# Modulated transformer block with causal attention and a routed mixture of experts

A Trainium2 kernel in raw Bass, and a series of changes to it. Each change is traced through the code, then its result is given.

The kernel runs four phases in turn: `prepare` normalises, modulates and projects the tokens, `attend` computes causal attention, `project` adds the residual and scores the experts, and `experts` runs the mixture. In `attend` each compute engine works through one shared list of events, in a loop over pairs of heads. The tensor engine forms the scores in `S` and `ST`, the weighted sums in `O` and their transpose, with the row groups added up, in `M`; the scalar engine applies `Exp` into the ring `prob`, the vector engine takes row maxima and divides by the row sums, and gpsimd prepares the negated maxima. Within a phase the engines are ordered by semaphores: a producer raises one with `then_inc`, and for most of those in `attend` the consumer's `Ledger` counts the expected increments and waits for them. Buffers such as `od`, `rl` and `prob` are rings that are indexed by block or unit number.

## The inputs

The reference program's inputs, by name, type and shape:

~~~text
L0_attn_x: float32 [1, 4096, 256]
L0_attn_Wq: float32 [16, 16]
L0_attn_Wk: float32 [16, 16]
L0_attn_Wv: float32 [16, 16]
L0_attn_Wu: float32 [256, 256]
L0_attn_bu: float32 [256]
L0_ffn_gate_w: float32 [16, 256]
L0_ffn_gate_bias: float32 [16]
L0_ffn_Wg: float32 [16, 128, 256]
L0_ffn_Wu: float32 [16, 128, 256]
L0_ffn_Wd: float32 [16, 256, 128]
L0_ffn_Ws_g: float32 [256, 256]
L0_ffn_Ws_u: float32 [256, 256]
L0_ffn_Ws_d: float32 [256, 256]
L0_c: float32 [1, 256]
L0_wmod: float32 [256, 1536]
~~~

## The kernel

This version passes the check below. Parts that the changes do not touch are left out, as marked.

~~~python
from contextlib import ExitStack
import concourse.bass as bass
from concourse import mybir
F32 = mybir.dt.float32
F32R = mybir.dt.float32r
BF16 = mybir.dt.bfloat16
ALU = mybir.AluOpType
ACT = mybir.ActivationFunctionType
AX_X = mybir.AxisListType.X
P = 128
T = 4096
D = 256
H = 16
C = D // H
NS = D // P
NT = T // P
BW = 512
NB = T // BW
TPB = BW // P
EPS = 1e-5
MASKED = -1e30
FLOOR = 0.25
HPAD = H + 1
QPARTS = (0, 0, 0, 1, 1, 2)
KPARTS = (0, 1, 2, 0, 1, 0)
ROWS = C * len(QPARTS)
SROWS = ROWS + 2
E = 16
TOPK = 4
NG = 4
TG = 2
RSCALE = 2.5
I = 128
U = E + 2
WU = 2 * NS * I + D
LEAD = 5
SW = 1
S_SLOTS = 3
ST_SLOTS = 3
M_SLOTS = 4
def prepare(nc, t, d):
    with ExitStack() as ctx:
        def sb(name, shape, dt):
            return ctx.enter_context(nc.sbuf_tensor(name, shape, dt))
        def sem(name):
            return ctx.enter_context(nc.semaphore(name))
        QKR = 4
# ... lines 48 to 67 left out
        tp = [ctx.enter_context(nc.psum_tensor(f"tp{i}", [P, BW], F32)) for i in range(2)]
        qk = [ctx.enter_context(nc.psum_tensor(f"qk{i}", [P, BW], F32)) for i in range(QKR)]
        modp = ctx.enter_context(nc.psum_tensor("modp", [P, BW], F32))
# ... lines 71 to 79 left out
        GT = NT // 4
        chunks = [(b, s, w) for b in range(NB) for s in range(NS) for w in range(2)]
        with nc.Block() as block:
            @block.sync
            def _(sp):
                xv = d["x"].rearrange("a (n p) c -> p (a n) c", p=P)
                sp.dma_start(ccol[:, :], d["c"].rearrange("a (s p) -> p (a s)", p=P),
                             allow_slow_non_contiguous=True).then_inc(s_c, 16)
                sp.dma_start(wmod[:, :, :], d["wmod"].rearrange("(s p) n -> p s n", p=P)).then_inc(s_wm, 16)
                for g in range(4):
                    sp.dma_start(t["x"][:, g * GT:(g + 1) * GT, :], xv[:, g * GT:(g + 1) * GT, :]).then_inc(s_x[g], 16)
                sp.wait_ge(s_const, 1)
                for which in ("qs", "ks"):
                    for k in range(3):
                        sp.dma_start(d[which][k, D:HPAD * C, :], t["qst"][0][0:C, :]).then_inc(s_zero, 16)
                for c, (b, s, w) in enumerate(chunks):
                    sp.wait_ge(s_p3, c + 1)
                    dst = d["ks" if w else "qs"][:, s * P:(s + 1) * P, b * BW:(b + 1) * BW]
                    sp.dma_start(dst.rearrange("k p n -> p k n"), parts[:, c % QKR, :, :]).then_inc(s_store[c % QKR], 16)
                for i in range(QKR):
                    sp.wait_ge(s_store[i], 16 * len(chunks) // QKR)
                sp.wait_ge(s_zero, 96)
            @block.gpsimd
            def _(pool):
                n = [0]
                def link(ins):
                    n[0] += 1
                    ins.then_inc(s_pool, 1)
                    pool.wait_ge(s_pool, n[0])
# ... lines 109 to 116 left out
                link(pool.affine_select(out=onb[:, :, :], in_=onb[:, :, :], compare_op=ALU.is_ge, fill=0.0,
                                        base=C - 1, pattern=[[C, P // C], [0, C]], channel_multiplier=-1))
                link(pool.memset(ones1[:, :], 1.0))
                link(pool.memset(t["maskq"][:, :], 0.0))
                link(pool.affine_select(out=t["maskq"][:, :], in_=t["maskq"][:, :], compare_op=ALU.is_ge,
                                        fill=MASKED, base=0, pattern=[[-1, P]], channel_multiplier=1))
                link(pool.memset(t["maskk"][:, :], 0.0))
                link(pool.affine_select(out=t["maskk"][:, :], in_=t["maskk"][:, :], compare_op=ALU.is_ge,
                                        fill=MASKED, base=0, pattern=[[1, P]], channel_multiplier=-1))
                link(pool.memset(t["v"][:, :, D:HPAD * C], 0.0))
                for i in range(2):
                    link(pool.memset(t["vpad"][i][:, :, C:32], 0.0))
                    link(pool.memset(t["vpad"][i][:, :, C:C + 1], 1.0))
                    link(pool.memset(t["kst"][i][ROWS:P, :], 1.0))
                    link(pool.memset(t["qst"][i][ROWS:P, :], 0.0))
                pool.memset(half[:, :], -0.5).then_inc(s_const, 1)
                pool.wait_ge(s_const, 2)
                def power(g):
                    pool.wait_ge(s_ve, g + 1)
                    c0, c1 = g * GT, (g + 1) * GT
                    pool.tensor_tensor(rstd[:, c0:c1], ve[:, c0:c1], half[:, c0:c1], ALU.pow).then_inc(s_rstd, 1)
                power(0)
                power(1)
# ... lines 140 to 147 left out
            def _(dve):
                n = [0]
                def link(ins):
                    n[0] += 1
                    ins.then_inc(s_dve, 1)
                    dve.wait_ge(s_dve, n[0])
                dve.wait_ge(s_const, 2)
                link(dve.tensor_copy(t["identb"][:, :], t["identf"][:, :]))
                link(dve.tensor_tensor(t["sel"][:, :], t["identf"][:, 0:32], t["identf"][:, 32:64], ALU.add))
                link(dve.tensor_tensor(t["sel"][:, :], t["sel"][:, :], t["identf"][:, 64:96], ALU.add))
                link(dve.tensor_tensor(t["sel"][:, :], t["sel"][:, :], t["identf"][:, 96:128], ALU.add))
                dve.wait_ge(s_wr, 16 * 3 * P // C)
                scale = float(D) ** -0.25
                for w in range(3):
                    ins = dve.scalar_tensor_tensor(
                        out=wbd[:, w, :].rearrange("p (h o) -> p h o", o=C), in0=onb[:, :, :],
                        scalar=scale if w < 2 else 1.0, in1=wrep[:, w, :].unsqueeze(1).broadcast_to([P, P // C, C]),
                        op0=ALU.mult, op1=ALU.mult)
                ins.then_inc(s_wbd, 1)
                def modulation():
                    dve.wait_ge(s_modp, 1)
                    link(dve.tensor_copy(t["mod"][:, :], modp[:, 0:12]))
                    for j in (1, 4):
                        dve.tensor_scalar(t["mod"][:, 2 * j:2 * j + 2], t["mod"][:, 2 * j:2 * j + 2],
                                          1.0, None, ALU.add).then_inc(s_mod, 1)
                def gates():
                    floor_gate(t["mod"][:, 10:12], gbt)
# ... lines 175 to 187 left out
                def statistics(g):
# ... lines 189 to 196 left out
                    dve.tensor_scalar(ve[:, ts[0]:ts[-1] + 1], mv[:, ts[0]:ts[-1] + 1, 1], EPS, None,
                                      ALU.add).then_inc(s_ve, 1)
                def normalised(b):
                    dve.wait_ge(s_rstd, b // 2 + 1)
                    if b >= 2:
                        dve.wait_ge(s_tp, NS * (b - 1))
                    for i in range(TPB * b, TPB * (b + 1)):
                        dve.tensor_scalar(xn[:, b % 2, i % TPB, :], t["x"][:, i, :], mv[:, i, 0:1], rstd[:, i:i + 1],
                                          ALU.subtract, ALU.mult).then_inc(s_xn, 1)
# ... lines 206 to 227 left out
            def _(act):
                for w, name in enumerate(("WqT", "WkT", "WvT")):
                    for h in range(P // C):
                        act.dma_start(wrep[h * C:(h + 1) * C, w, :], d[name]).then_inc(s_wr, 16)
                act.dma_start(burow[:, :], d["bu"].rearrange("(a n) -> a n", a=1)).then_inc(s_bu, 16)
                act.wait_ge(s_c, 16)
                act.activation(scol[:, :], ccol[:, :], ACT.Silu).then_inc(s_silu, 1)
                act.wait_ge(s_mod, 2)
                def modulated(b):
                    for s in range(NS):
                        act.wait_ge(s_tp, NS * b + s + 1)
                        act.activation(hT[:, b, s, :], tp[s][:, :], ACT.Identity,
                                       scale=t["mod"][:, 2 + s:3 + s], bias=t["mod"][:, s:s + 1]).then_inc(s_hT, 1)
                def part2(c):
                    i = c % QKR
                    act.wait_ge(s_r, c + 1)
                    act.activation(parts[:, i, 1, :], rest[:, i, :], ACT.Copy).then_inc(s_p2, 1)
                modulated(0)
                for c, (b, s, w) in enumerate(chunks):
                    i = c % QKR
                    if c % 4 == 0 and b + 1 < NB:
                        modulated(b + 1)
                    act.wait_ge(s_qk, c + 1)
                    if c >= QKR:
                        act.wait_ge(s_store[i], 16 * (c // QKR))
                    act.activation(parts[:, i, 0, :], qk[i][:, :], ACT.Copy).then_inc(s_p1, 1)
                    if c >= 1:
                        part2(c - 1)
                part2(len(chunks) - 1)
            @block.tensor
            def _(pe):
# ... lines 259 to 270 left out
                def turn(b):
                    pe.wait_ge(s_xn, TPB * (b + 1))
                    for s in range(NS):
                        if b:
                            pe.wait_ge(s_hT, NS * (b - 1) + s + 1)
                        for i in range(TPB):
                            ins = pe.transpose(tp[s][:, i * P:(i + 1) * P],
                                               xn[:, b % 2, i, s * P:(s + 1) * P], t["identf"][:, :])
                        ins.then_inc(s_tp, 1)
                turn(0)
                for c, (b, s, w) in enumerate(chunks):
# ... lines 282 to 285 left out
                    if c >= QKR:
                        pe.wait_ge(s_r, c - QKR + 1)
                    pe.matmul(qk[c % QKR][:, :], wbd[:, w, :], hT[:, b, s, :],
                              start=True, stop=True).then_inc(s_qk, 1)
                pe.wait_ge(s_mod, 3)
                pe.matmul(modp[:, :], ones1[:, :], grow[:, :], start=True, stop=True).then_inc(s_bc, 1)
PV_LAG, YO_LAG, MT_LAG = 6, 5, 9
UNITS = [(slot, j, k) for slot in (0, 1) for j in range(NB) for k in range(TPB * (j + 1))]
NU = len(UNITS)
WRAP = 12
def tile_jobs(slot, j):
    jobs = []
    for r in range(TPB):
# ... lines 299 to 302 left out
def schedule():
# ... lines 304 to 328 left out
    for s in range(NU + WRAP):
# ... lines 330 to 335 left out
        later = [(at, e) for at, e in later if at != s]
        slot, j, k = UNITS[s % NU]
        early = [e for _, e in later if k == 0 and e == ("MT", (slot, j))]
        events += early
        later = [(at, e) for at, e in later if e not in early]
        events.append(("ST", (s, slot, j, k)))
        if k == TPB * NB - 1:
            later.append((s + 3, ("FREE", slot)))
        if k == 3 and j == 3:
            later.append((s + 1, ("V", 1 - slot)))
        if s >= WRAP and (s - WRAP) % (NU // 4) == 0:
            events.append(("X", (s - WRAP) // (NU // 4)))
        g = s - PV_LAG
# ... lines 349 to 359 left out
class Ledger:
    def __init__(self, eng, sems):
        self.eng, self.sems = eng, sems
        self.n, self.seen, self.base = {}, {}, {}
    def raised(self, name, by=1):
        self.n[name] = self.n.get(name, 0) + by
        return self.n[name]
    def wait(self, name, mark=None):
        mark = self.n.get(name, 0) if mark is None else mark
        if mark > self.seen.get(name, 0):
            self.seen[name] = mark
            self.eng.wait_ge(self.sems[name], mark - self.base.get(name, 0))
    def settle(self):
        self.eng.drain()
# ... lines 374 to 380 left out
def attend(nc, t, d):
    with ExitStack() as ctx:
        def sb(name, shape, dt):
            return ctx.enter_context(nc.sbuf_tensor(name, shape, dt))
        NP = 8
        prob = sb("prob", [P, NP, BW], F32)
        mx = sb("mx", [P, M_SLOTS, TPB, NB // SW], F32)
        mq = sb("mq", [P, M_SLOTS, TPB], F32)
        nm = sb("nm", [P, M_SLOTS, TPB], F32)
        mt = sb("mt", [P, M_SLOTS, TPB, 2], BF16)
        od = sb("od", [P, 2, BW], F32)
        rl = sb("rl", [P, 2, TPB], F32)
        tok = sb("tok", [1, 2], F32)
        S = [ctx.enter_context(nc.psum_tensor(f"S{i}", [P, SW * BW], F32)) for i in range(S_SLOTS)]
        ST = [ctx.enter_context(nc.psum_tensor(f"ST{i}", [P, BW], F32)) for i in range(ST_SLOTS)]
        O = ctx.enter_context(nc.psum_tensor("O", [P, BW], F32))
        M = ctx.enter_context(nc.psum_tensor("M", [P, BW], F32))
        names = ("s_full", "s_read", "s_last_read", "st_full", "exp_done", "pv_done", "od_done", "m_full",
                 "m_split", "mt_full", "m_copied", "y_full", "y_done", "v_full", "dve_chain", "pool_chain",
                 "heads_free", "stack0", "stack1", "y_chain")
        q = {n: ctx.enter_context(nc.semaphore("at_" + n)) for n in names}
        s_vp, s_vc = ctx.enter_context(nc.semaphore("vp_full")), ctx.enter_context(nc.semaphore("v_copied"))
        qst, kst, vpad = t["qst"], t["kst"], t["vpad"]
        prologue, turn = schedule()
        def run(eng, section, over=()):
            def part(events, h):
                section(events, led, h)
                for name in over:
                    led.wait(name)
                led.settle()
            led = Ledger(eng, q)
            part(prologue, 0)
            before = led.ahead()
            with eng.Fori(0, H // 2) as pair:
                part(turn, pair * 2)
            after = led.ahead()
            assert all(after[k] == before.get(k, 0) for k in after), (before, after)
        LOADED = 16 * (len(QPARTS) + len(KPARTS))
# ... lines 419 to 424 left out
        with nc.Block() as block:
            @block.sync
            def _(sp):
                load(sp, 0, 0)
                sp.sem_inc(q["heads_free"], 1)
                with sp.Fori(0, H // 2) as pair:
                    h = pair * 2
                    for n, slot in enumerate((1, 0)):
                        sp.wait_ge(q["heads_free"], n + 1)
                        load(sp, slot, h + 1 + n)
                    sp.drain()
                    sp.nop().then_inc(q["heads_free"], -2)
            @block.tensor
            def _(pe):
                read = []
                mrow = {}
                def section(events, led, _):
                    if not read:
                        led.raised("stack0", LOADED)
                        led.wait("stack0")
                    for kind, e in events:
                        if kind == "S":
                            n, (slot, j, r, c, k0, k1), last = e
                            if read and j == 0 and r == 0:
                                led.raised(f"stack{slot}", LOADED)
                                led.wait(f"stack{slot}")
                            if n >= S_SLOTS:
                                led.wait(*read[n - S_SLOTS])
                            src = "s_last_read" if last else "s_read"
                            read.append((src, led.raised(src)))
                            qc = (TPB * j + r) * P
                            for a in range(k0, k1, BW):
# ... lines 457 to 460 left out
                                if diag:
                                    ins = pe.matmul(S[n % S_SLOTS][:, b - P - k0:b - k0], t["identb"][:, :],
                                                    t["maskq"][:, :], start=False, stop=True)
                            ins.then_inc(q["s_full"], 1)
                        elif kind == "VP":
                            if e >= ST_SLOTS:
                                pe.wait_ge(s_vc, e - ST_SLOTS + 1)
                            for i in range(2):
                                n = 2 * e + i
# ... lines 470 to 474 left out
                        elif kind == "MT":
                            slot, j = e
                            led.raised("mt_full")
                            led.wait("mt_full")
                            led.wait("m_copied")
                            led.wait("y_done")
                            for i in range(TPB):
                                ins = pe.matmul(M[ROWS:SROWS, i * P:(i + 1) * P], mt[:, j % M_SLOTS, i, :],
# ... lines 483 to 485 left out
                        elif kind == "ST":
                            s, slot, j, k = e
                            if k == 0:
                                led.wait("m_copied", mrow[(slot, j)])
                            if s == 0:
                                pe.wait_ge(s_vc, NT // 2)
                            led.wait("exp_done", s - ST_SLOTS + 1)
                            c0 = max(0, k - TPB * j) * P
                            diag = k >= TPB * j
                            q0 = j * BW
                            ins = pe.matmul(ST[s % ST_SLOTS][:, c0:BW], kst[slot][0:SROWS, k * P:(k + 1) * P],
                                            qst[slot][0:SROWS, q0 + c0:q0 + BW], start=True, stop=not diag)
                            if diag:
                                ins = pe.matmul(ST[s % ST_SLOTS][:, c0:c0 + P], t["identb"][:, :],
                                                t["maskk"][:, :], start=False, stop=True)
                            ins.then_inc(q["st_full"], 1)
                            led.raised("exp_done")
                        elif kind == "PV":
                            g, slot, j, G = e
                            if G == 0:
                                led.wait("od_done")
                                if j == 0:
                                    led.raised("v_full")
                                    led.wait("v_full")
                            led.wait("exp_done", TPB * (g + 1))
                            for r in range(TPB):
                                k = TPB * G + r
                                c0 = r * P if G == j else 0
                                row = 32 * r if j else 0
                                ins = pe.matmul(O[row:row + 32, c0:BW], vpad[slot][:, k, :],
                                                prob[:, (TPB * g + r) % NP, c0:BW],
                                                start=(G == 0 if j else r == 0),
                                                stop=(G == j if j else r == 3), tile_position=(0, row),
                                                skip_group_check=True)
                            ins.then_inc(q["pv_done"], 1)
                            if G == j:
                                led.raised("od_done")
                        elif kind == "YO":
                            slot, j = e
                            led.wait("od_done")
                            led.wait("m_copied")
                            led.wait("y_done")
                            rows = P if j else 32
                            for i in range(TPB):
                                ins = pe.matmul(M[:, 32 * i:32 * i + 32], od[0:rows, j % 2, i * P:(i + 1) * P],
                                                t["sel"][0:rows, :], start=True, stop=True)
                            ins.then_inc(q["y_full"], 1)
                            led.raised("y_done")
                run(pe, section, over=("m_copied", "y_done"))
            @block.scalar
            def _(act):
                def vcopy(slot, head):
                    act.activation(vpad[slot][:, :, 0:C], t["v"][:, :, bass.ds(head * C, C)],
                                   ACT.Copy).then_inc(q["v_full"], 1)
                def section(events, led, h):
                    for kind, e in events:
                        if kind == "VP":
                            act.wait_ge(s_vp, e + 1)
                            act.activation(t["v"][:, 2 * e:2 * e + 2, 0:D],
                                           ST[e % ST_SLOTS][:, :].rearrange("p (a n) -> p a n", a=2),
                                           ACT.Copy).then_inc(s_vc, 1)
                        elif kind == "MT":
                            slot, j = e
                            led.raised("m_split")
                            led.wait("m_split")
                            act.activation(qst[slot][ROWS:SROWS, j * BW:(j + 1) * BW], M[ROWS:SROWS, :],
                                           ACT.Copy).then_inc(q["m_copied"], 1)
                        elif kind == "ST":
                            s, slot, j, k = e
                            led.raised("st_full")
                            led.wait("st_full")
                            if s % TPB == 0:
                                led.wait("pv_done", (s - NP) // TPB + 1)
                            c0 = max(0, k - TPB * j) * P
                            act.activation(prob[:, s % NP, c0:BW], ST[s % ST_SLOTS][:, c0:BW],
                                           ACT.Exp).then_inc(q["exp_done"], 1)
                        elif kind == "PV":
                            led.raised("pv_done")
                        elif kind == "OD":
                            slot, j = e
                            led.wait("pv_done")
                            rows = P if j else 32
                            act.activation(od[0:rows, j % 2, :], O[0:rows, :], ACT.Copy).then_inc(q["od_done"], 1)
                        elif kind == "V":
                            if events is prologue:
                                act.wait_ge(s_vc, NT // 2)
                                vcopy(0, 0)
                            else:
                                vcopy(e, h + (1 if e else 2))
                        elif kind == "FREE":
                            act.activation(tok[:, 0:1], t["mod"][0:1, 0:1], ACT.Copy).then_inc(q["heads_free"], 1)
                run(act, section)
            @block.vector
            def _(dve):
                def section(events, led, h):
                    for kind, e in events:
                        if kind == "S":
                            n, (slot, j, r, c, k0, k1), last = e
                            led.raised("s_full")
                            led.wait("s_full")
                            ins = dve.tensor_reduce(mx[:, j % M_SLOTS, r, c:c + 1], S[n % S_SLOTS][:, 0:k1 - k0],
                                                    AX_X, ALU.max)
                            if not last:
                                ins.then_inc(q["s_read"], 1)
                                continue
                            ins.then_inc(q["dve_chain"], 1)
                            led.raised("dve_chain")
                            led.wait("dve_chain")
                            dve.tensor_reduce(mq[:, j % M_SLOTS, :], mx[:, j % M_SLOTS, :, 0:c + 1], AX_X,
                                              ALU.max).then_inc(q["m_full"], 1)
                        elif kind == "YO":
                            slot, j = e
                            led.raised("y_full")
                            led.wait("y_full")
                            y = M[:, 0:32 * TPB].rearrange("p (a c) -> p a c", c=32)
                            dve.reciprocal(rl[:, j % 2, :], y[:, :, C]).then_inc(q["y_chain"], 1)
                            led.raised("y_chain")
                            led.wait("y_chain")
                            dve.tensor_tensor(
                                t["y"][:, TPB * j:TPB * j + TPB, bass.ds((h + slot) * C, C)], y[:, :, 0:C],
                                rl[:, j % 2, :].unsqueeze(2).broadcast_to([P, TPB, C]),
                                ALU.mult).then_inc(q["y_done"], 1)
                run(dve, section)
            @block.gpsimd
            def _(pool):
                def section(events, led, h):
                    for kind, e in events:
                        if kind == "X":
                            x = t["x"][:, bass.ds(h * 2 + e, 1), :].rearrange("p a n -> p (a n)")
                            pool.tensor_tensor(x, x, t["gab"][:, D:2 * D], ALU.add)
                        elif kind == "S" and e[2]:
                            j = e[1][1] % M_SLOTS
                            led.raised("m_full")
                            led.wait("m_full")
                            pool.tensor_scalar(nm[:, j, :], mq[:, j, :], -1.0, None,
                                               ALU.mult).then_inc(q["s_last_read"], 1)
                            pool.tensor_scalar(mt[:, j, :, 0], mq[:, j, :], -1.0, None,
                                               ALU.mult).then_inc(q["pool_chain"], 1)
                            led.raised("pool_chain")
                            led.wait("pool_chain")
                            pool.tensor_tensor(mt[:, j, :, 1], nm[:, j, :], mt[:, j, :, 0],
                                               ALU.subtract).then_inc(q["mt_full"], 1)
                run(pool, section)
def project(nc, t, d):
    with ExitStack() as ctx:
        def sb(name, shape, dt):
            return ctx.enter_context(nc.sbuf_tensor(name, shape, dt))
        def sem(name):
            return ctx.enter_context(nc.semaphore(name))
        WR = 3
        QT = 2 * TPB
# ... lines 637 to 658 left out
        tpy = [ctx.enter_context(nc.psum_tensor(f"tpy{i}", [P, BW], F32)) for i in range(2)]
        pj = [ctx.enter_context(nc.psum_tensor(f"pj{i}", [P, BW], F32)) for i in range(2)]
        tpx = [ctx.enter_context(nc.psum_tensor(f"tpx{i}", [P, BW], F32)) for i in range(2)]
        gl = [ctx.enter_context(nc.psum_tensor(f"gl{i}", [P, 2, P], F32)) for i in range(2)]
# ... lines 663 to 669 left out
        STEPS = NB + 5
        with nc.Block() as block:
            @block.sync
            def _(sp):
                for u in range(U):
                    if u >= WR:
                        sp.wait_ge(s_cut, u - WR + 1)
                    sp.dma_start(wraw[:, u % WR, :], d["wcat"][u]).then_inc(s_w[u % WR], 16)
            @block.scalar
            def _(act):
# ... lines 680 to 682 left out
                def turned(b):
                    if b >= 1:
                        act.wait_ge(s_pj, 2 * b)
                    for s in range(NS):
                        act.wait_ge(s_tpy, NS * b + s + 1)
                        act.activation(yT[:, s, :], tpy[s][:, :], ACT.Copy).then_inc(s_yT, 1)
                def sigmoid(g):
                    act.wait_ge(s_gl, g + 1)
# ... lines 691 to 693 left out
                def weights(g):
                    act.wait_ge(s_tpc, g + 1)
                    act.activation(cwT[:, g, :], gl[g % 2][:, 1, :], ACT.Copy).then_inc(s_cwT, 1)
                    act.wait_ge(s_cwT, g + 1)
                    dst = d["cw"][g].rearrange("e (a k) -> (e a) k", k=P)
# ... lines 699 to 726 left out
            def _(pool):
                pool.memset(half[:, :], -0.5).then_inc(s_half, 1)
                pool.wait_ge(s_half, 1)
                for b in range(NB):
                    pool.wait_ge(s_ve, b + 1)
                    pool.tensor_tensor(rstd[:, b % 2, :], ve[:, b % 2, :], half[:, :], ALU.pow).then_inc(s_rstd, 1)
                    for u in cuts[b]:
                        pool.wait_ge(s_hi, u + 1)
                        pool.tensor_tensor(wlo[:, u, :], wraw[:, u % WR, :], whi[:, u, :],
                                           ALU.subtract).then_inc(s_cut, 1)
            @block.vector
            def _(dve):
                n = [0]
                def link(ins):
                    n[0] += 1
                    ins.then_inc(s_dve, 1)
                    dve.wait_ge(s_dve, n[0])
                dve.wait_ge(s_wu, 16)
                for s in range(NS):
                    dve.tensor_tensor(wu[:, s, :], wu[:, s, :], t["gab"][:, 0:D], ALU.mult).then_inc(s_wus, 1)
                def residual(b):
                    for i in range(2):
                        dve.wait_ge(s_pj, 2 * b + i + 1)
                        x = t["x"][:, TPB * b + 2 * i:TPB * b + 2 * i + 2, :]
                        dve.tensor_tensor(x, x, pj[i][:, :].rearrange("p (a n) -> p a n", a=2),
                                          ALU.add).then_inc(s_x1r, 1)
                    dve.wait_ge(s_x1r, 2 * b + 2)
                    for i in range(TPB):
                        ins = dve.bn_stats(stats[:, b % 2, i, :], t["x"][:, TPB * b + i, :])
                    link(ins)
                    for i in range(TPB):
                        ins = dve.bn_aggr(mv[:, b % 2, i, :], stats[:, b % 2, i, :])
                    link(ins)
                    dve.tensor_scalar(ve[:, b % 2, :], mv[:, b % 2, :, 1], EPS, None, ALU.add).then_inc(s_ve, 1)
                def normalised(b):
                    dve.wait_ge(s_rstd, b + 1)
                    if b >= 2:
                        dve.wait_ge(s_tpx, NS * (b - 1))
                    for i in range(TPB):
                        dve.tensor_scalar(xn[:, b % 2, i, :], t["x"][:, TPB * b + i, :], mv[:, b % 2, i, 0:1],
                                          rstd[:, b % 2, i:i + 1], ALU.subtract, ALU.mult).then_inc(s_xn, 1)
                def router(g):
                    score = sc[:, g * QT:(g + 1) * QT, :]
                    dve.wait_ge(s_sig, g + 1)
                    dve.wait_ge(s_bias, 16)
                    link(dve.tensor_tensor(sfc[:, :, :], score, bias[:, :].unsqueeze(1).broadcast_to([P, QT, E]),
                                           ALU.add))
                    g4 = sfc[:, :, :].rearrange("p t (g k) -> p t g k", k=E // NG)
                    pairs = [(a, b) for a in range(4) for b in range(a + 1, 4)]
                    for m, (a, b) in enumerate(pairs):
                        dst = gtmp if m else gs
                        link(dve.tensor_tensor(dst[:, :, :], g4[:, :, :, a], g4[:, :, :, b], ALU.add))
                        if m:
                            link(dve.tensor_tensor(gs[:, :, :], gs[:, :, :], gtmp[:, :, :], ALU.max))
                    for i in range(NG):
                        ins = dve.memset(grank[:, :, i:i + 1], float(NG - 1 - i))
                    link(ins)
                    for k in range(1, NG):
                        n = NG - k
                        link(dve.tensor_tensor(gtmp[:, :, 0:n], gs[:, :, 0:n], gs[:, :, k:NG], ALU.is_ge))
                        link(dve.tensor_tensor(grank[:, :, k:NG], grank[:, :, k:NG], gtmp[:, :, 0:n], ALU.add))
                        link(dve.tensor_tensor(grank[:, :, 0:n], grank[:, :, 0:n], gtmp[:, :, 0:n], ALU.subtract))
                    link(dve.tensor_scalar(gtmp[:, :, :], grank[:, :, :], float(TG) - 0.5, None, ALU.is_lt))
                    keep = gtmp[:, :, :].unsqueeze(3).broadcast_to([P, QT, NG, E // NG])
                    link(dve.tensor_tensor(g4, g4, keep, ALU.mult))
                    link(dve.tensor_scalar(gtmp[:, :, :], gtmp[:, :, :], -1.0, -MASKED, ALU.add, ALU.mult))
                    link(dve.tensor_tensor(g4, g4, keep, ALU.add))
                    for i in range(QT):
                        ins = dve.max(top[:, i, :], sfc[:, i, :])
                    link(ins)
                    link(dve.memset(top[:, :, TOPK:8], MASKED))
                    for i in range(QT):
                        ins = dve.match_replace(left[:, i, :], top[:, i, :], sfc[:, i, :], MASKED)
                    link(ins)
                    link(dve.tensor_tensor(left[:, :, :], sfc[:, :, :], left[:, :, :], ALU.is_gt))
                    link(dve.tensor_tensor(score, score, left[:, :, :], ALU.mult))
                    link(dve.tensor_reduce(wsum[:, :], score, AX_X, ALU.add))
                    link(dve.tensor_scalar(wsum[:, :], wsum[:, :], 1e-20, None, ALU.add))
                    link(dve.reciprocal(wsum[:, :], wsum[:, :]))
                    link(dve.tensor_scalar(wsum[:, :], wsum[:, :], RSCALE, None, ALU.mult))
                    dve.tensor_tensor(cwe[:, g, :].rearrange("p (e a) -> p a e", e=E), score,
                                      wsum[:, :].unsqueeze(2).broadcast_to([P, QT, E]), ALU.mult).then_inc(s_cw, 1)
                for k in range(STEPS):
                    if 0 <= k - 1 < NB:
                        residual(k - 1)
                    if 0 <= k - 2 < NB:
                        normalised(k - 2)
                    if k >= 5 and k % 2:
                        router((k - 5) // 2)
            @block.tensor
            def _(pe):
                def turn(b):
                    for s in range(NS):
                        if b >= 1:
                            pe.wait_ge(s_yT, NS * (b - 1) + s + 1)
                        for i in range(TPB):
                            ins = pe.transpose(tpy[s][:, i * P:(i + 1) * P],
                                               t["y"][:, TPB * b + i, s * P:(s + 1) * P], t["identf"][:, :])
                        ins.then_inc(s_tpy, 1)
# ... lines 826 to 857 left out
                def weights(g):
                    pe.wait_ge(s_cw, g + 1)
                    pe.transpose(gl[g % 2][:, 1, :], cwe[:, g, :], t["identf"][:, :]).then_inc(s_tpc, 1)
                for k in range(STEPS):
                    if k < NB:
# ... lines 863 to 874 left out
def experts(nc, t, d):
    with ExitStack() as ctx:
        def sb(name, shape, dt):
            return ctx.enter_context(nc.sbuf_tensor(name, shape, dt))
        whi, wlo, h2 = t["whi"], t["wlo"], t["h2"]
        HC = E // 4
# ... lines 881 to 889 left out
        hg = [ctx.enter_context(nc.psum_tensor(f"hg{i}", [P, BW], F32)) for i in range(2)]
        hu = [ctx.enter_context(nc.psum_tensor(f"hu{i}", [P, BW], F32)) for i in range(2)]
        ya = [ctx.enter_context(nc.psum_tensor(f"ya{i}", [P, NS, BW], F32)) for i in range(2)]
# ... lines 893 to 895 left out
        q = {n: ctx.enter_context(nc.semaphore("ex_" + n)) for n in names}
# ... lines 897 to 904 left out
        NQ = len(seq)
        with nc.Block() as block:
            @block.sync
            def _(sp):
                sp.sem_inc(q["cw_free"], 2)
                with sp.Fori(0, NB // 2) as pair:
                    b = pair * 2
                    for p in range(2):
                        sp.dma_start(x1[:, p, :], d["x1"][bass.ds(b + p, 1), :, :].rearrange("a p n -> (a p) n")
                                     ).then_inc(q[f"x1_in{p}"], 16)
                        for k in range(4):
                            sp.wait_ge(q["cw_free"], 4 * p + k + 1)
                            src = d["cw"][bass.ds(pair, 1), k * HC:(k + 1) * HC, p * BW:(p + 1) * BW]
                            sp.dma_start(cwb[:, k % 2 * HC:(k % 2 + 1) * HC, :], src.broadcast_to([P, HC, BW])
                                         ).then_inc(q[f"cw_in{k % 2}"], 16)
                    for p in range(2):
                        sp.wait_ge(q["out_full"], p + 1)
                        dst = d["out"][bass.ds((b + p) * TPB, TPB), :, :].rearrange("a p n -> p a n")
                        sp.dma_start(dst, x1[:, p, :].rearrange("p (a n) -> p a n", a=TPB)
                                     ).then_inc(q[f"out_done{p}"], 16)
                    for p in range(2):
                        sp.wait_ge(q[f"out_done{p}"], 16)
                    sp.drain()
                    for n, c in (("cw_free", 8), ("out_full", 2), ("out_done0", 16), ("out_done1", 16)):
                        sp.nop().then_inc(q[n], -c)
            @block.gpsimd
            def _(pool):
                pool.sem_inc(q["h_free"], 2)
                with pool.Fori(0, NB // 2) as pair:
                    b = pair * 2
                    for p in range(2):
                        pool.wait_ge(q["h_free"], p + 1)
                        src = h2[:, bass.ds(b + p, 1), :, :].rearrange("p a s n -> p (a s) n")
                        pool.tensor_copy(hhi[:, p, :, :], src).then_inc(q["h_full"], 1)
                        pool.drain()
                        pool.tensor_tensor(hlo[:, p, :, :], src, hhi[:, p, :, :], ALU.subtract).then_inc(q["h_full"], 1)
                    pool.drain()
                    pool.nop().then_inc(q["h_free"], -2)
# ... lines 943 to 986 left out
            def _(act):
# ... lines 988 to 992 left out
                def token(name):
                    act.activation(tok[:, 0:1], t["mod"][0:1, 0:1], ACT.Copy).then_inc(q[name], 1)
                def high(n):
                    act.wait_ge(q["pr_full"], n + 1)
                    act.activation(ahi[:, n % 2, :], pr[:, n % 2, :], ACT.Copy).then_inc(q["ahi_done"], 1)
                    if seq[n][1] < E and seq[n][1] % HC == HC - 1:
                        token("cw_free")
# ... lines 1000 to 1011 left out
            def _(dve):
                with dve.Fori(0, NB // 2) as pair:
                    b = pair * 2
                    chain = [0]
                    def summed(p):
                        dve.wait_ge(q["y_full"], p + 1)
                        for s in range(NS):
                            dve.tensor_tensor(z[:, s, :], ya[p][:, s, :],
                                              h2[:, bass.ds(b + p, 1), s, :].rearrange("p a n -> p (a n)"), ALU.add).then_inc(q["z_add"], 1)
                    def result(p):
                        dve.wait_ge(q["zt_full"], p + 1)
                        dve.wait_ge(q[f"x1_in{p}"], 16)
                        dve.tensor_tensor(x1[:, p, :], x1[:, p, :], ya[p][:, :, :].rearrange("p s n -> p (s n)"),
                                          ALU.add).then_inc(q["out_full"], 1)
                    for n in range(NQ):
                        p, u = seq[n]
# ... lines 1028 to 1051 left out
def build(nc, d):
    with ExitStack() as ctx:
        def sb(c, name, shape, dt):
            return c.enter_context(nc.sbuf_tensor(name, shape, dt))
# ... lines 1056 to 1061 left out
        with ExitStack() as mid:
            t["gab"] = sb(mid, "gab", [P, 2 * D], F32)
            t["x"] = sb(mid, "xres", [P, NT, D], F32)
            with ExitStack() as early:
                t["identb"] = sb(early, "identb", [P, P], BF16)
                t["maskq"] = sb(early, "maskq", [P, P], BF16)
                t["maskk"] = sb(early, "maskk", [P, P], BF16)
                t["sel"] = sb(early, "sel", [P, 32], F32)
                t["wbd"] = sb(early, "wbd", [P, 3, P], F32)
                t["v"] = sb(early, "v", [P, NT, HPAD * C], F32)
                t["vpad"] = [sb(early, f"vpad{i}", [P, NT, 32], F32) for i in range(2)]
                t["qst"] = [sb(early, f"qst{i}", [P, T], BF16) for i in range(2)]
                t["kst"] = [sb(early, f"kst{i}", [P, T], BF16) for i in range(2)]
                prepare(nc, t, d)
                attend(nc, t, d)
            for name in ("whi", "wlo"):
                t[name] = ctx.enter_context(nc.sbuf_tensor(name, [P, U, WU], F32R, side="right"))
            project(nc, t, d)
        experts(nc, t, d)
_OUT = ((1, T, D), "float32")
def kernel(**inputs):
# ... lines 1083 to 1099 left out
    d = {k[3:]: nc.dram_tensor(k, v.shape, mybir.dt.from_np(v.dtype), kind="ExternalInput").ap()
         for k, v in arrays.items()}
    for name in ("qs", "ks"):
        d[name] = nc.dram_tensor(name, [3, HPAD * C, T], BF16).ap()
    d["x1"] = nc.dram_tensor("x1", [NB, P, TPB * D], F32).ap()
    d["cw"] = nc.dram_tensor("cw", [NB // 2, E, 2 * BW], F32).ap()
    out = nc.dram_tensor("out_0", _OUT[0], mybir.dt.from_np(_np.dtype(_OUT[1])), kind="ExternalOutput").ap()
# ... lines 1107 to 1111 left out
~~~

## The check

Each version is built for the chip and then run in the instruction-level simulator with its race detector on. The run must end, and the outputs must be finite and agree with the reference within bounds. A version can fail by a data race (a PSUM bank conflict among them), a semaphore race, a deadlock, NaN or inf, wrong values, a read of memory that it has not written, or a refusal by the build. The simulator fills memory that was never written with NaN and refuses most reads of bytes that still belong to an earlier tile.

## Change 1, to the kernel above

~~~diff
--- before.py
+++ after.py
@@ -153,9 +153,6 @@
                     dve.wait_ge(s_dve, n[0])
                 dve.wait_ge(s_const, 2)
                 link(dve.tensor_copy(t["identb"][:, :], t["identf"][:, :]))
-                link(dve.tensor_tensor(t["sel"][:, :], t["identf"][:, 0:32], t["identf"][:, 32:64], ALU.add))
-                link(dve.tensor_tensor(t["sel"][:, :], t["sel"][:, :], t["identf"][:, 64:96], ALU.add))
-                link(dve.tensor_tensor(t["sel"][:, :], t["sel"][:, :], t["identf"][:, 96:128], ALU.add))
                 dve.wait_ge(s_wr, 16 * 3 * P // C)
                 scale = float(D) ** -0.25
                 for w in range(3):
@@ -389,6 +386,7 @@
         nm = sb("nm", [P, M_SLOTS, TPB], F32)
         mt = sb("mt", [P, M_SLOTS, TPB, 2], BF16)
         od = sb("od", [P, 2, BW], F32)
+        ys = sb("ys", [P, 2, TPB, C + 1], F32)
         rl = sb("rl", [P, 2, TPB], F32)
         tok = sb("tok", [1, 2], F32)
         S = [ctx.enter_context(nc.psum_tensor(f"S{i}", [P, SW * BW], F32)) for i in range(S_SLOTS)]
@@ -527,8 +525,8 @@
                             led.wait("y_done")
                             rows = P if j else 32
                             for i in range(TPB):
-                                ins = pe.matmul(M[:, 32 * i:32 * i + 32], od[0:rows, j % 2, i * P:(i + 1) * P],
-                                                t["sel"][0:rows, :], start=True, stop=True)
+                                ins = pe.transpose(M[:, i * P:i * P + rows], od[0:rows, j % 2, i * P:(i + 1) * P],
+                                                   t["identf"][0:rows, 0:rows])
                             ins.then_inc(q["y_full"], 1)
                             led.raised("y_done")
                 run(pe, section, over=("m_copied", "y_done"))
@@ -597,10 +595,16 @@
                             slot, j = e
                             led.raised("y_full")
                             led.wait("y_full")
-                            y = M[:, 0:32 * TPB].rearrange("p (a c) -> p a c", c=32)
-                            dve.reciprocal(rl[:, j % 2, :], y[:, :, C]).then_inc(q["y_chain"], 1)
+                            y = ys[:, j % 2, :, :]
+                            if j:
+                                part = M[:, :].rearrange("p (a r c) -> p a c r", a=TPB, r=4)[:, :, 0:C + 1, :]
+                                dve.tensor_reduce(y, part, AX_X, ALU.add).then_inc(q["y_chain"], 1)
+                            else:
+                                part = M[:, :].rearrange("p (a c) -> p a c", a=TPB)[:, :, 0:C + 1]
+                                dve.tensor_copy(y, part).then_inc(q["y_chain"], 1)
                             led.raised("y_chain")
                             led.wait("y_chain")
+                            dve.reciprocal(rl[:, j % 2, :], y[:, :, C]).then_inc(q["y_chain"], 1)
                             dve.tensor_tensor(
                                 t["y"][:, TPB * j:TPB * j + TPB, bass.ds((h + slot) * C, C)], y[:, :, 0:C],
                                 rl[:, j % 2, :].unsqueeze(2).broadcast_to([P, TPB, C]),
@@ -1066,7 +1070,6 @@
                 t["identb"] = sb(early, "identb", [P, P], BF16)
                 t["maskq"] = sb(early, "maskq", [P, P], BF16)
                 t["maskk"] = sb(early, "maskk", [P, P], BF16)
-                t["sel"] = sb(early, "sel", [P, 32], F32)
                 t["wbd"] = sb(early, "wbd", [P, 3, P], F32)
                 t["v"] = sb(early, "v", [P, NT, HPAD * C], F32)
                 t["vpad"] = [sb(early, f"vpad{i}", [P, NT, 32], F32) for i in range(2)]
~~~

The change drops `t["sel"]`, has the tensor engine transpose `od` into `M`, and lets the vector engine gather the row groups into `ys` before `reciprocal` and the final multiply. Two things are to be checked: whether every column of `M` that `part` reads was written by the same event's transposes, and whether `reciprocal`'s write of `rl` has landed before `tensor_tensor` reads it.

`ins = pe.transpose(M[:, i * P:i * P + rows], ...)` writes 128 columns per token tile when `j` is nonzero, so four tiles fill all 512 columns of `M`, and `part` takes columns 128a + 32r + c with c below 17. For `j` of 0, `rows` is 32: the tiles write 128a to 128a + 31 and `part` takes 128a to 128a + 16. The last transpose raises `y_full`, which the vector engine awaits. Every column read is written.

The sum or copy into `ys` raises `y_chain`, and one raised-and-wait pair stands before `reciprocal`. `reciprocal` writes `rl[:, j % 2, :]` and raises `y_chain` again, but `tensor_tensor` follows at once and reads `rl` with no wait. The Trainium skill's page "VectorE: DVE Perf Modes" says the drain between vector instructions does not make such a read safe. The first `YO` event already races on `rl`.

Each event also adds two to the semaphore but one to the ledger, so later waits before `reciprocal` are met too early. That needs a second event, so `rl` is met first.

Verdict: it fails with a data race.

Result: the version failed with a data race.

~~~text
RaceCondition: Single-core race (core 0)
READ(rl) without proper synchronization with prior op WRITE(rl) which is DVE instruction #236, but this READ is only synchronized with DVE instructions through #235.
Prior Instruction I-4110 : DVE Reciprocal wait:S[at_y_chain]>=1 out=[dt.float32@rl_set:[[8, 128], [1, 4]]] in=[dt.float32@ys_set+16:[[136, 128], [17, 4]]]  update:S[at_y_chain]++1
Current Instruction I-4111 : DVE TensorTensor out=[dt.float32@h2_set:R[DVE_tmp_4118][[8192, 128], [256, 4], [1, 16]]] in=[dt.float32@ys_set:[[136, 128], [17, 4], [1, 16]], dt.float32@rl_set:[[8, 128], [1, 4], [0, 16]]] op=AluOpType.mult  update:S[at_y_done]++1
~~~

## Change 2, to the kernel above

~~~diff
--- before.py
+++ after.py
@@ -153,9 +153,6 @@
                     dve.wait_ge(s_dve, n[0])
                 dve.wait_ge(s_const, 2)
                 link(dve.tensor_copy(t["identb"][:, :], t["identf"][:, :]))
-                link(dve.tensor_tensor(t["sel"][:, :], t["identf"][:, 0:32], t["identf"][:, 32:64], ALU.add))
-                link(dve.tensor_tensor(t["sel"][:, :], t["sel"][:, :], t["identf"][:, 64:96], ALU.add))
-                link(dve.tensor_tensor(t["sel"][:, :], t["sel"][:, :], t["identf"][:, 96:128], ALU.add))
                 dve.wait_ge(s_wr, 16 * 3 * P // C)
                 scale = float(D) ** -0.25
                 for w in range(3):
@@ -389,6 +386,7 @@
         nm = sb("nm", [P, M_SLOTS, TPB], F32)
         mt = sb("mt", [P, M_SLOTS, TPB, 2], BF16)
         od = sb("od", [P, 2, BW], F32)
+        ys = sb("ys", [P, 2, TPB, C + 1], F32)
         rl = sb("rl", [P, 2, TPB], F32)
         tok = sb("tok", [1, 2], F32)
         S = [ctx.enter_context(nc.psum_tensor(f"S{i}", [P, SW * BW], F32)) for i in range(S_SLOTS)]
@@ -527,8 +525,8 @@
                             led.wait("y_done")
                             rows = P if j else 32
                             for i in range(TPB):
-                                ins = pe.matmul(M[:, 32 * i:32 * i + 32], od[0:rows, j % 2, i * P:(i + 1) * P],
-                                                t["sel"][0:rows, :], start=True, stop=True)
+                                ins = pe.transpose(M[:, i * P:i * P + rows], od[0:rows, j % 2, i * P:(i + 1) * P],
+                                                   t["identf"][0:rows, 0:rows])
                             ins.then_inc(q["y_full"], 1)
                             led.raised("y_done")
                 run(pe, section, over=("m_copied", "y_done"))
@@ -1066,7 +1064,6 @@
                 t["identb"] = sb(early, "identb", [P, P], BF16)
                 t["maskq"] = sb(early, "maskq", [P, P], BF16)
                 t["maskk"] = sb(early, "maskk", [P, P], BF16)
-                t["sel"] = sb(early, "sel", [P, 32], F32)
                 t["wbd"] = sb(early, "wbd", [P, 3, P], F32)
                 t["v"] = sb(early, "v", [P, NT, HPAD * C], F32)
                 t["vpad"] = [sb(early, f"vpad{i}", [P, NT, 32], F32) for i in range(2)]
~~~

The change drops `t["sel"]`, allocates `ys`, and replaces the `YO` matmuls with transposes of `od` into `M`, leaving the vector engine's `YO` code as it was. Two things are to be checked: whether the columns of `M` that `y` reads hold each token tile's complete sums for `j` zero and nonzero, and whether no remaining line reads `t["sel"]`.

`y = M[:, 0:32 * TPB].rearrange("p (a c) -> p a c", c=32)` covers columns 0 to 127 on all partitions and looks for token tile a at 32a. The transposes now put tile i at `M[:, i * P:i * P + rows]`. For `j` of 0, `rows` is 32, so the columns written are 0 to 31, 128 to 159, 256 to 287 and 384 to 415. `MT` also writes `M`, but only partitions `ROWS:SROWS`, which are 96 and 97.

`UNITS` starts at `j` of 0 and the single `O` takes blocks one after another, so this is the first `YO`. Its `reciprocal` reads `y[:, :, C]`, columns 16, 48, 80 and 112, and on the other partitions the last three have never been written. For nonzero `j`, columns 0 to 127 hold four unsummed row groups of tile 0 alone, which gives wrong values, but in a later block.

The allocation of `t["sel"]`, its three writes and its matmul operand all go, and no printed line still names it. The version reads unwritten `M`.

Verdict: it reads memory that it has not written, or goes out of bounds.

Result: the version read memory that it had not written, or went out of bounds.

~~~text
RuntimeError: Attempt to read data for psum tensor M (id: 15) accessed memory that's partially uninitialized
~~~

## Change 3, to the kernel above

~~~diff
--- before.py
+++ after.py
@@ -153,9 +153,6 @@
                     dve.wait_ge(s_dve, n[0])
                 dve.wait_ge(s_const, 2)
                 link(dve.tensor_copy(t["identb"][:, :], t["identf"][:, :]))
-                link(dve.tensor_tensor(t["sel"][:, :], t["identf"][:, 0:32], t["identf"][:, 32:64], ALU.add))
-                link(dve.tensor_tensor(t["sel"][:, :], t["sel"][:, :], t["identf"][:, 64:96], ALU.add))
-                link(dve.tensor_tensor(t["sel"][:, :], t["sel"][:, :], t["identf"][:, 96:128], ALU.add))
                 dve.wait_ge(s_wr, 16 * 3 * P // C)
                 scale = float(D) ** -0.25
                 for w in range(3):
@@ -389,6 +386,7 @@
         nm = sb("nm", [P, M_SLOTS, TPB], F32)
         mt = sb("mt", [P, M_SLOTS, TPB, 2], BF16)
         od = sb("od", [P, 2, BW], F32)
+        ys = sb("ys", [P, 2, TPB, C + 1], F32)
         rl = sb("rl", [P, 2, TPB], F32)
         tok = sb("tok", [1, 2], F32)
         S = [ctx.enter_context(nc.psum_tensor(f"S{i}", [P, SW * BW], F32)) for i in range(S_SLOTS)]
@@ -527,8 +525,8 @@
                             led.wait("y_done")
                             rows = P if j else 32
                             for i in range(TPB):
-                                ins = pe.matmul(M[:, 32 * i:32 * i + 32], od[0:rows, j % 2, i * P:(i + 1) * P],
-                                                t["sel"][0:rows, :], start=True, stop=True)
+                                ins = pe.transpose(M[:, i * P:i * P + rows], od[0:rows, j % 2, i * P:(i + 1) * P],
+                                                   t["identf"][0:rows, 0:rows])
                             ins.then_inc(q["y_full"], 1)
                             led.raised("y_done")
                 run(pe, section, over=("m_copied", "y_done"))
@@ -597,7 +595,15 @@
                             slot, j = e
                             led.raised("y_full")
                             led.wait("y_full")
-                            y = M[:, 0:32 * TPB].rearrange("p (a c) -> p a c", c=32)
+                            y = ys[:, j % 2, :, :]
+                            if j:
+                                part = M[:, :].rearrange("p (a r c) -> p a c r", a=TPB, r=4)[:, :, 0:C + 1, :]
+                                dve.tensor_reduce(y, part, AX_X, ALU.add).then_inc(q["y_chain"], 1)
+                            else:
+                                part = M[:, :].rearrange("p (a c) -> p a c", a=TPB)[:, :, 0:C + 1]
+                                dve.tensor_copy(y, part).then_inc(q["y_chain"], 1)
+                            led.raised("y_chain")
+                            led.wait("y_chain")
                             dve.reciprocal(rl[:, j % 2, :], y[:, :, C]).then_inc(q["y_chain"], 1)
                             led.raised("y_chain")
                             led.wait("y_chain")
@@ -1066,7 +1072,6 @@
                 t["identb"] = sb(early, "identb", [P, P], BF16)
                 t["maskq"] = sb(early, "maskq", [P, P], BF16)
                 t["maskk"] = sb(early, "maskk", [P, P], BF16)
-                t["sel"] = sb(early, "sel", [P, 32], F32)
                 t["wbd"] = sb(early, "wbd", [P, 3, P], F32)
                 t["v"] = sb(early, "v", [P, NT, HPAD * C], F32)
                 t["vpad"] = [sb(early, f"vpad{i}", [P, NT, 32], F32) for i in range(2)]
~~~

The change replaces the `t["sel"]` matmuls with transposes of `od` into `M`, and the vector engine sums or copies the row groups into `ys` before dividing. Two things are to be checked: whether the `y_chain` waits order the writes of `ys` and `rl` before their reads, and whether `part` picks exactly the columns of `M` the transposes wrote, for either value of `rows`.

The sum or copy into `ys[:, j % 2, :, :]` carries one `y_chain` increment, and a raised-and-wait pair stands between it and `reciprocal`, which reads `y[:, :, C]`. `reciprocal` writes `rl` and carries the second increment, and a second pair stands before `tensor_tensor` reads `ys` and `rl`. Two increments meet two ledger counts per event, so the marks stay in step. `tensor_tensor` raises `y_done`, which the next `YO` or `MT` awaits before writing `M`; the next `y_full` follows from that, so no slot is rewritten while it is read.

For nonzero `j`, `rows` is 128 and row group r of tile a lands at column 128a + 32r. `part` puts r innermost, and `tensor_reduce` adds the four groups for 17 columns: 16 values and the ones column at `C`. For `j` of 0, `row = 32 * r if j else 0` accumulates everything in rows 0 to 31, the transposes write 128a to 128a + 31, and `tensor_copy` takes the first 17. Each read finds written, complete sums.

Verdict: it passes the check.

Result: the version passed the check.

## Change 4, on top of change 3

~~~diff
--- before.py
+++ after.py
@@ -120,9 +120,6 @@
                 link(pool.memset(t["maskq"][:, :], 0.0))
                 link(pool.affine_select(out=t["maskq"][:, :], in_=t["maskq"][:, :], compare_op=ALU.is_ge,
                                         fill=MASKED, base=0, pattern=[[-1, P]], channel_multiplier=1))
-                link(pool.memset(t["maskk"][:, :], 0.0))
-                link(pool.affine_select(out=t["maskk"][:, :], in_=t["maskk"][:, :], compare_op=ALU.is_ge,
-                                        fill=MASKED, base=0, pattern=[[1, P]], channel_multiplier=-1))
                 link(pool.memset(t["v"][:, :, D:HPAD * C], 0.0))
                 for i in range(2):
                     link(pool.memset(t["vpad"][i][:, :, C:32], 0.0))
@@ -286,7 +283,7 @@
                               start=True, stop=True).then_inc(s_qk, 1)
                 pe.wait_ge(s_mod, 3)
                 pe.matmul(modp[:, :], ones1[:, :], grow[:, :], start=True, stop=True).then_inc(s_bc, 1)
-PV_LAG, YO_LAG, MT_LAG = 6, 5, 9
+PV_LAG, YO_LAG, MT_LAG, DIAG_LAG = 6, 5, 9, 2
 UNITS = [(slot, j, k) for slot in (0, 1) for j in range(NB) for k in range(TPB * (j + 1))]
 NU = len(UNITS)
 WRAP = 12
@@ -336,6 +333,8 @@
         events += early
         later = [(at, e) for at, e in later if e not in early]
         events.append(("ST", (s, slot, j, k)))
+        if k >= TPB * j:
+            later.append((s + DIAG_LAG, ("DIAG", (s, j, k))))
         if k == TPB * NB - 1:
             later.append((s + 3, ("FREE", slot)))
         if k == 3 and j == 3:
@@ -393,7 +392,7 @@
         ST = [ctx.enter_context(nc.psum_tensor(f"ST{i}", [P, BW], F32)) for i in range(ST_SLOTS)]
         O = ctx.enter_context(nc.psum_tensor("O", [P, BW], F32))
         M = ctx.enter_context(nc.psum_tensor("M", [P, BW], F32))
-        names = ("s_full", "s_read", "s_last_read", "st_full", "exp_done", "pv_done", "od_done", "m_full",
+        names = ("s_full", "s_read", "s_last_read", "st_full", "exp_done", "pv_done", "od_done", "diag_exp", "masked", "m_full",
                  "m_split", "mt_full", "m_copied", "y_full", "y_done", "v_full", "dve_chain", "pool_chain",
                  "heads_free", "stack0", "stack1", "y_chain")
         q = {n: ctx.enter_context(nc.semaphore("at_" + n)) for n in names}
@@ -489,15 +488,13 @@
                                 pe.wait_ge(s_vc, NT // 2)
                             led.wait("exp_done", s - ST_SLOTS + 1)
                             c0 = max(0, k - TPB * j) * P
-                            diag = k >= TPB * j
                             q0 = j * BW
-                            ins = pe.matmul(ST[s % ST_SLOTS][:, c0:BW], kst[slot][0:SROWS, k * P:(k + 1) * P],
-                                            qst[slot][0:SROWS, q0 + c0:q0 + BW], start=True, stop=not diag)
-                            if diag:
-                                ins = pe.matmul(ST[s % ST_SLOTS][:, c0:c0 + P], t["identb"][:, :],
-                                                t["maskk"][:, :], start=False, stop=True)
-                            ins.then_inc(q["st_full"], 1)
+                            pe.matmul(ST[s % ST_SLOTS][:, c0:BW], kst[slot][0:SROWS, k * P:(k + 1) * P],
+                                      qst[slot][0:SROWS, q0 + c0:q0 + BW], start=True, stop=True
+                                      ).then_inc(q["st_full"], 1)
                             led.raised("exp_done")
+                        elif kind == "DIAG":
+                            led.raised("masked")
                         elif kind == "PV":
                             g, slot, j, G = e
                             if G == 0:
@@ -506,6 +503,8 @@
                                     led.raised("v_full")
                                     led.wait("v_full")
                             led.wait("exp_done", TPB * (g + 1))
+                            if G == j:
+                                led.wait("masked")
                             for r in range(TPB):
                                 k = TPB * G + r
                                 c0 = r * P if G == j else 0
@@ -555,8 +554,14 @@
                             if s % TPB == 0:
                                 led.wait("pv_done", (s - NP) // TPB + 1)
                             c0 = max(0, k - TPB * j) * P
+                            if k >= TPB * j and c0 + P < BW:
+                                act.activation(prob[:, s % NP, c0:c0 + P], ST[s % ST_SLOTS][:, c0:c0 + P],
+                                               ACT.Exp).then_inc(q["diag_exp"], 1)
+                                c0 += P
                             act.activation(prob[:, s % NP, c0:BW], ST[s % ST_SLOTS][:, c0:BW],
                                            ACT.Exp).then_inc(q["exp_done"], 1)
+                            if k == TPB * j + TPB - 1:
+                                act.activation(tok[:, 0:1], t["mod"][0:1, 0:1], ACT.Copy).then_inc(q["diag_exp"], 1)
                         elif kind == "PV":
                             led.raised("pv_done")
                         elif kind == "OD":
@@ -619,6 +624,14 @@
                         if kind == "X":
                             x = t["x"][:, bass.ds(h * 2 + e, 1), :].rearrange("p a n -> p (a n)")
                             pool.tensor_tensor(x, x, t["gab"][:, D:2 * D], ALU.add)
+                        elif kind == "DIAG":
+                            s, j, k = e
+                            c0 = (k - TPB * j) * P
+                            led.raised("diag_exp")
+                            led.wait("diag_exp")
+                            square = prob[:, s % NP, c0:c0 + P]
+                            pool.affine_select(out=square, in_=square, compare_op=ALU.is_ge, fill=0.0, base=0,
+                                               pattern=[[1, P]], channel_multiplier=-1).then_inc(q["masked"], 1)
                         elif kind == "S" and e[2]:
                             j = e[1][1] % M_SLOTS
                             led.raised("m_full")
@@ -1071,7 +1084,6 @@
             with ExitStack() as early:
                 t["identb"] = sb(early, "identb", [P, P], BF16)
                 t["maskq"] = sb(early, "maskq", [P, P], BF16)
-                t["maskk"] = sb(early, "maskk", [P, P], BF16)
                 t["wbd"] = sb(early, "wbd", [P, 3, P], F32)
                 t["v"] = sb(early, "v", [P, NT, HPAD * C], F32)
                 t["vpad"] = [sb(early, f"vpad{i}", [P, NT, 32], F32) for i in range(2)]
~~~

The change drops `t["maskk"]` and its matmul, and zeroes the diagonal squares of `prob` with a gpsimd `affine_select` after `Exp`, signalled through `diag_exp` and `masked`. Two things are to be checked: whether each diagonal square is completely written before `affine_select` and masked before `PV` reads it, and whether successive scalar-engine writes of `tok[:, 0:1]` are ordered against one another.

For a block's first three diagonal units the square gets its own `Exp`, which raises `diag_exp`. In the fourth, `c0` is 384, one `Exp` writes the square, and the `tok` copy queued behind it raises `diag_exp`. Four increments meet four `DIAG` waits and give four `masked`, for which `PV` waits when `G == j`. The counts match.

`tok[:, 0:1]` is written by that copy and by `FREE`. Slot 0 has 144 units; unit 143 issues the copy, and `FREE` falls due at step 146. At unit 144 the `pv_done` wait asks for (144 - 8) // 4 + 1 = 35, groups 0 to 34, while the copy belongs to group 35. `g = s - PV_LAG` reaches that group's first unit, 140, only at step 146, after the due events have left `later`. The `st_full` of unit 145 rests on 143 `exp_done`; even unit 146's rests on 144, raised by the `Exp` in front of the copy. `FREE` waits for nothing, so the two writes race. Both copy one element that nobody reads, so a chip would take no harm, but the race detector objects.

Verdict: it fails with a data race.

Result: the version failed with a data race.

~~~text
RaceCondition: Single-core race (core 0)
WRITE(tok) without proper synchronization with prior op WRITE(tok) which is Activation instruction #319, but this WRITE is only synchronized with Activation instructions through #317.
Prior Instruction I-3517 : ACT Activation out=[dt.float32@tok_set:[[2, 1], [1, 1]]] in=[dt.float32@mod_set:[[12, 1], [1, 1]], 0, 1, 0] func=ActivationFunctionType.Copy  update:S[at_diag_exp]++1
Current Instruction I-3525 : ACT Activation out=[dt.float32@tok_set:[[2, 1], [1, 1]]] in=[dt.float32@mod_set:[[12, 1], [1, 1]], 0, 1, 0] func=ActivationFunctionType.Copy  update:S[at_heads_free]++1
~~~

## Change 5, on top of change 3

~~~diff
--- before.py
+++ after.py
@@ -120,9 +120,6 @@
                 link(pool.memset(t["maskq"][:, :], 0.0))
                 link(pool.affine_select(out=t["maskq"][:, :], in_=t["maskq"][:, :], compare_op=ALU.is_ge,
                                         fill=MASKED, base=0, pattern=[[-1, P]], channel_multiplier=1))
-                link(pool.memset(t["maskk"][:, :], 0.0))
-                link(pool.affine_select(out=t["maskk"][:, :], in_=t["maskk"][:, :], compare_op=ALU.is_ge,
-                                        fill=MASKED, base=0, pattern=[[1, P]], channel_multiplier=-1))
                 link(pool.memset(t["v"][:, :, D:HPAD * C], 0.0))
                 for i in range(2):
                     link(pool.memset(t["vpad"][i][:, :, C:32], 0.0))
@@ -286,7 +283,7 @@
                               start=True, stop=True).then_inc(s_qk, 1)
                 pe.wait_ge(s_mod, 3)
                 pe.matmul(modp[:, :], ones1[:, :], grow[:, :], start=True, stop=True).then_inc(s_bc, 1)
-PV_LAG, YO_LAG, MT_LAG = 6, 5, 9
+PV_LAG, YO_LAG, MT_LAG, DIAG_LAG = 6, 5, 9, 2
 UNITS = [(slot, j, k) for slot in (0, 1) for j in range(NB) for k in range(TPB * (j + 1))]
 NU = len(UNITS)
 WRAP = 12
@@ -336,6 +333,8 @@
         events += early
         later = [(at, e) for at, e in later if e not in early]
         events.append(("ST", (s, slot, j, k)))
+        if k >= TPB * j:
+            later.append((s + DIAG_LAG, ("DIAG", (s, j, k))))
         if k == TPB * NB - 1:
             later.append((s + 3, ("FREE", slot)))
         if k == 3 and j == 3:
@@ -388,12 +387,12 @@
         od = sb("od", [P, 2, BW], F32)
         ys = sb("ys", [P, 2, TPB, C + 1], F32)
         rl = sb("rl", [P, 2, TPB], F32)
-        tok = sb("tok", [1, 2], F32)
+        tok = sb("tok", [1, 2 * NB + 2], F32)
         S = [ctx.enter_context(nc.psum_tensor(f"S{i}", [P, SW * BW], F32)) for i in range(S_SLOTS)]
         ST = [ctx.enter_context(nc.psum_tensor(f"ST{i}", [P, BW], F32)) for i in range(ST_SLOTS)]
         O = ctx.enter_context(nc.psum_tensor("O", [P, BW], F32))
         M = ctx.enter_context(nc.psum_tensor("M", [P, BW], F32))
-        names = ("s_full", "s_read", "s_last_read", "st_full", "exp_done", "pv_done", "od_done", "m_full",
+        names = ("s_full", "s_read", "s_last_read", "st_full", "exp_done", "pv_done", "od_done", "diag_exp", "masked", "m_full",
                  "m_split", "mt_full", "m_copied", "y_full", "y_done", "v_full", "dve_chain", "pool_chain",
                  "heads_free", "stack0", "stack1", "y_chain")
         q = {n: ctx.enter_context(nc.semaphore("at_" + n)) for n in names}
@@ -489,15 +488,13 @@
                                 pe.wait_ge(s_vc, NT // 2)
                             led.wait("exp_done", s - ST_SLOTS + 1)
                             c0 = max(0, k - TPB * j) * P
-                            diag = k >= TPB * j
                             q0 = j * BW
-                            ins = pe.matmul(ST[s % ST_SLOTS][:, c0:BW], kst[slot][0:SROWS, k * P:(k + 1) * P],
-                                            qst[slot][0:SROWS, q0 + c0:q0 + BW], start=True, stop=not diag)
-                            if diag:
-                                ins = pe.matmul(ST[s % ST_SLOTS][:, c0:c0 + P], t["identb"][:, :],
-                                                t["maskk"][:, :], start=False, stop=True)
-                            ins.then_inc(q["st_full"], 1)
+                            pe.matmul(ST[s % ST_SLOTS][:, c0:BW], kst[slot][0:SROWS, k * P:(k + 1) * P],
+                                      qst[slot][0:SROWS, q0 + c0:q0 + BW], start=True, stop=True
+                                      ).then_inc(q["st_full"], 1)
                             led.raised("exp_done")
+                        elif kind == "DIAG":
+                            led.raised("masked")
                         elif kind == "PV":
                             g, slot, j, G = e
                             if G == 0:
@@ -506,6 +503,8 @@
                                     led.raised("v_full")
                                     led.wait("v_full")
                             led.wait("exp_done", TPB * (g + 1))
+                            if G == j:
+                                led.wait("masked")
                             for r in range(TPB):
                                 k = TPB * G + r
                                 c0 = r * P if G == j else 0
@@ -555,8 +554,16 @@
                             if s % TPB == 0:
                                 led.wait("pv_done", (s - NP) // TPB + 1)
                             c0 = max(0, k - TPB * j) * P
+                            if k >= TPB * j and c0 + P < BW:
+                                act.activation(prob[:, s % NP, c0:c0 + P], ST[s % ST_SLOTS][:, c0:c0 + P],
+                                               ACT.Exp).then_inc(q["diag_exp"], 1)
+                                c0 += P
                             act.activation(prob[:, s % NP, c0:BW], ST[s % ST_SLOTS][:, c0:BW],
                                            ACT.Exp).then_inc(q["exp_done"], 1)
+                            if k == TPB * j + TPB - 1:
+                                i = slot * NB + j
+                                act.activation(tok[:, i:i + 1], t["mod"][0:1, 0:1],
+                                               ACT.Copy).then_inc(q["diag_exp"], 1)
                         elif kind == "PV":
                             led.raised("pv_done")
                         elif kind == "OD":
@@ -619,6 +626,14 @@
                         if kind == "X":
                             x = t["x"][:, bass.ds(h * 2 + e, 1), :].rearrange("p a n -> p (a n)")
                             pool.tensor_tensor(x, x, t["gab"][:, D:2 * D], ALU.add)
+                        elif kind == "DIAG":
+                            s, j, k = e
+                            c0 = (k - TPB * j) * P
+                            led.raised("diag_exp")
+                            led.wait("diag_exp")
+                            square = prob[:, s % NP, c0:c0 + P]
+                            pool.affine_select(out=square, in_=square, compare_op=ALU.is_ge, fill=0.0, base=0,
+                                               pattern=[[1, P]], channel_multiplier=-1).then_inc(q["masked"], 1)
                         elif kind == "S" and e[2]:
                             j = e[1][1] % M_SLOTS
                             led.raised("m_full")
@@ -1071,7 +1086,6 @@
             with ExitStack() as early:
                 t["identb"] = sb(early, "identb", [P, P], BF16)
                 t["maskq"] = sb(early, "maskq", [P, P], BF16)
-                t["maskk"] = sb(early, "maskk", [P, P], BF16)
                 t["wbd"] = sb(early, "wbd", [P, 3, P], F32)
                 t["v"] = sb(early, "v", [P, NT, HPAD * C], F32)
                 t["vpad"] = [sb(early, f"vpad{i}", [P, NT, 32], F32) for i in range(2)]
~~~

The change moves the causal mask from the `t["maskk"]` matmul to a gpsimd `affine_select` on `prob`, and widens `tok` so that each `(slot, j)` signals `diag_exp` through its own column. Two things are to be checked: whether writes sharing a `tok` column, `FREE`'s included, are ordered, and whether the `diag_exp` and `masked` counts match the square each wait guards.

The `diag_exp` copies use column `i = slot * NB + j`, 0 to 15, one per `(slot, j)`. `FREE` still writes `tok[:, 0:1]`, the column of slot 0 with `j` of 0. Slot 1 ends at unit 287, so its `FREE` falls due at step 290. The schedule runs to `NU + WRAP`, 300, and step 291 is `UNITS[3]`, (0, 0, 3), whose copy writes column 0 again.

Between the two, the scalar engine takes units 290 and 291; neither is a multiple of `TPB`, so they wait on `st_full` alone. Unit 291's matmul waits for 291 - 3 + 1 = 289 `exp_done`, units 0 to 288, while `FREE` is queued behind the `Exp` of unit 289. A `pv_done` of the last group, units 284 to 287, reaches less far. The two writes of column 0 race. Both copy one element that nobody reads, so a chip would take no harm, but the race detector objects.

Three square `Exp` and one copy raise `diag_exp` four times per block, against four `DIAG` waits and four `masked` before the `PV` with `G == j`. Those counts match.

Verdict: it fails with a data race.

Result: the version failed with a data race.

~~~text
RaceCondition: Single-core race (core 0)
WRITE(tok) without proper synchronization with prior op WRITE(tok) which is Activation instruction #518, but this WRITE is only synchronized with Activation instructions through #515.
Prior Instruction I-3915 : ACT Activation out=[dt.float32@tok_set:[[18, 1], [1, 1]]] in=[dt.float32@mod_set:[[12, 1], [1, 1]], 0, 1, 0] func=ActivationFunctionType.Copy  update:S[at_heads_free]++1
Current Instruction I-3923 : ACT Activation out=[dt.float32@tok_set:[[18, 1], [1, 1]]] in=[dt.float32@mod_set:[[12, 1], [1, 1]], 0, 1, 0] func=ActivationFunctionType.Copy  update:S[at_diag_exp]++1
~~~
